# A change to a kernel

A Trainium2 kernel in raw Bass. Each change is traced through the code before it is run; then its result is given, and at the end why.

## The inputs

From the reference program:

~~~python
kernel_name = 'mk_vit_tower_d2_tok_img1024_r4_d17c4e'
~~~

The reference program's inputs, by name, type and shape:

~~~text
x: float32 [16, 3, 96, 96]
L0_tok_W: float32 [256, 768]
L0_tok_b: float32 [256]
L0_tok_cls_token: float32 [1, 1, 256]
L0_tok_pos_embed: float32 [1, 37, 256]
L0_attn_W_kv: float32 [256, 64]
L0_attn_g_kv: float32 [64]
L0_attn_W_kdec: float32 [64, 256]
L0_attn_W_vdec: float32 [64, 256]
L0_attn_W_q: float32 [256, 128]
L0_attn_W_qdec: float32 [128, 256]
L0_attn_W_krope: float32 [256, 512]
L0_attn_W_qrope: float32 [128, 512]
L0_attn_W_o: float32 [256, 256]
L0_ffn_shared_up: float32 [1, 256, 1024]
L0_ffn_shared_down: float32 [1, 1024, 256]
L0_ffn_routed_up: float32 [8, 256, 1024]
L0_ffn_routed_down: float32 [8, 1024, 256]
L0_ffn_router_w: float32 [256, 8]
L1_attn_w_in: float32 [256, 256]
L1_attn_w_x: float32 [256, 96]
L1_attn_w_dt: float32 [64, 256]
L1_attn_b_dt: float32 [256]
L1_attn_A_log: float32 [256, 16]
L1_attn_Dp: float32 [256]
L1_ffn_gate_weight: float32 [64, 256]
L1_ffn_e_bias: float32 [64]
L1_ffn_w1: float32 [64, 128, 256]
L1_ffn_w2: float32 [64, 256, 128]
L1_ffn_w3: float32 [64, 128, 256]
L1_ffn_shared_gate: float32 [256, 256]
L1_ffn_shared_up: float32 [256, 256]
L1_ffn_shared_down: float32 [256, 256]
~~~

## The kernel

This version passes the check below. Parts that the changes do not touch are left out, as marked.

~~~python
from contextlib import ExitStack
import numpy as np
import concourse.bass as bass
from concourse import mybir
F32 = mybir.dt.float32
BF16 = mybir.dt.bfloat16
ALU = mybir.AluOpType
ACT = mybir.ActivationFunctionType
AX = mybir.AxisListType
P = 128
B = 16
T = 37
NT = B * T
NTILE = -(-NT // P)
ROWS = [min(P, NT - P * t) for t in range(NTILE)]
NPAD = NTILE * P
HALF = NT // 2
D = 256
# ... lines 19 to 26 left out
GROUPS = [(g * GR, min(GR, NT - g * GR)) for g in range(-(-NT // GR))]
# ... lines 28 to 36 left out
TS = 192
# ... lines 38 to 48 left out
E1, F1 = 66, 128
NR1, NGRP, TOPG, TOPK = 64, 8, 4, 8
# ... lines 51 to 66 stand in the diff
REMOVED = -3e38
def vit_tower(nc, A, out):
    ctx = ExitStack()
    with ctx:
        def sb(name, shape, dt=F32):
            return ctx.enter_context(nc.sbuf_tensor(name, shape, dt))
        def sem(name):
            return ctx.enter_context(nc.semaphore(name))
        PS = ctx.enter_context(nc.psum_tensor("PS", [P, 8, 512], F32))
        h = sb("h", [P, NTILE, D])
        xn = sb("xn", [P, NTILE, D])
        xT = sb("xT", [P, 2, NPAD])
# ... lines 79 to 84 left out
        identb = sb("identb", [P, P], BF16)
# ... lines 86 to 88 left out
        before = sb("before", [P, 8, 8])
# ... lines 90 to 182 left out
        ITERS_AT, BIG_AT, BEFORE_LAST = NIT0, NIT0 + 1, NIT0 + 2
        items = sb("items", [1, BEFORE_LAST + SLOTS0], mybir.dt.int32)
# ... lines 185 to 201 left out
        inp3 = sb("inp3", [96, NT], BF16)
        a_neg = sb("a_neg", [P, 2, NS])
# ... lines 204 to 210 stand in the diff
        iota1 = sb("iota1", [P, TS])
        negslot = sb("negslot", [P, 1])
        tokens = sb("tokens", [P, NTILE + 1, 3], BF16)
        found = sb("found", [P, 2])
        idx_nxt = sb("idx_nxt", [P, 2], mybir.dt.uint32)
        idx_cur = sb("idx_cur", [P, 2, 2], mybir.dt.uint32)
        gate_cur = sb("gate_cur", [P, 2])
        xg = nc.dram_tensor("xg", (XROWS, XGW), F32, kind="Internal").ap()
        acc = [nc.dram_tensor(f"acc{q}", (XROWS, D), F32, kind="Internal").ap() for q in range(2)]
# ... lines 220 to 225 left out
        chosen = sb("chosen", [P, NTILE, NR1])
# ... lines 227 to 241 stand in the diff
        pos_in = sem("pos_in")
        attn_in = sem("attn_in")
        attn2_in = sem("attn2_in")
        route_in = sem("route_in")
# ... lines 246 to 295 left out
        sig_ready, choice_ready = sem("sig_ready"), sem("choice_ready")
        w1up_in = [sem(f"w1up_in{s}") for s in range(SLOTS1)]
        w1dn_in = [sem(f"w1dn_in{s}") for s in range(SLOTS1)]
        route1_mm, route1_step, lists_ready = sem("route1_mm"), sem("route1_step"), sem("lists_ready")
        gu_mm, silu_ready, hT_ready = sem("gu_mm"), sem("silu_ready"), sem("hT_ready")
        y1_mm, y1_taken, out_done = sem("y1_mm"), sem("y1_taken"), sem("out_done")
        items1_in, xg_in = sem("items1_in"), sem("xg_in")
        row_steps, oh_ready, l_mm, idx_ready = (sem(n) for n in ("row_steps", "oh_ready", "l_mm", "idx_ready"))
        xe1_in = [sem(f"xe1_in{q}") for q in range(2)]
        wsp_in = [sem(f"wsp_in{q}") for q in range(GROUP)]
# ... lines 306 to 314 stand in the diff
        def low_product(eng, n):
            if n in BY_POOL:
                eng.wait_ge(hcg_ready, sum(k <= n for k in BY_POOL))
            else:
                eng.wait_ge(hc_ready, sum(k not in BY_POOL for k in range(n + 1)))
        def out_bank(x, grp):
# ... lines 321 to 326 stand in the diff
                eng.wait_ge(xn_act, 2 * l + t - 1)
            else:
                eng.wait_ge(xn_ready, 3 * l + (3 if t == NTILE - 1 else t + 1))
        def normed_from(l, t):
            return h[:, t, :] if l < 3 else PS[:, t // 2, (t % 2) * D:(t % 2 + 1) * D]
        XT_BANK = (0, 2, 0, 3)
# ... lines 333 to 338 left out
        def _(sp):
# ... lines 340 to 350 left out
            for dst, name in ((wqa, "wqa"), (wqb, "wqb"), (ropeq, "ropeq"), (wkar, "wkar"), (wkbr, "wkbr")):
# ... lines 352 to 358 stand in the diff
                              (b_dt[:, :], "b_dt"), (a_log[:, :, :], "a_log"), (d_p[:, :], "d_p"),
# ... lines 360 to 367 left out
            part = NIT0 * TS // SLOTS0
            for s in range(SLOTS0):
                sp.dma_start(rows_by_expert[s * part:(s + 1) * part].rearrange("(p r) d -> p r d", p=P),
                             zeros[:, :].unsqueeze(1).broadcast_to([P, part // P, D])).then_inc(y_out[s], 16)
# ... lines 372 to 413 left out
            for t in range(NTILE):
                xn_landed(sp, 3, t)
                sp.dma_start(xg[t * P:t * P + ROWS[t], 0:D], xn[0:ROWS[t], t, :]).then_inc(xg_in, 16)
            def load_up(d, x, s):
                e = sp.value_load(lists[0:1, d], min_val=0, max_val=NR1 - 1)
                sp.wait_ge(gu_mm, x * 2 - 2)
                sp.dma_start(w1s[:, s, 0:W1U], A["w1"][e, :, 0:W1U]).then_inc(w1up_in[s], 16)
                return e
            def load_down(e, x, s):
                sp.wait_ge(y1_mm, x * 3 - 3)
                sp.dma_start(w1s[:, s, W1U:W1C], A["w1"][e, :, W1U:W1C]).then_inc(w1dn_in[s], 16)
            def load_sparse(i, q):
                e = sp.value_load(lists[0:1, bass.ds(i * GROUP + (SE + q), 1)], min_val=0, max_val=NR1 - 1)
# ... lines 427 to 457 stand in the diff
        WO_BANK = (6, 6, 6, 0, 1)
# ... lines 459 to 461 left out
        def _(pool):
# ... lines 463 to 545 left out
            def gather_items(half):
                for q in range(2):
                    nc.gpsimd.indirect_dma_start(
# ... lines 549 to 555 stand in the diff
            with pool.Fori(0, mixed) as i:
                for s in range(2):
                    hh = first_half(i, s)
                    pool.wait_ge(idx_ready, hh + 2)
                    passed()
                    gather_items(1 - s)
                    for q in range(2):
                        pool.wait_ge(ysp_ready, hh * 2 + (2 + q + 1))
                        pool.wait_ge(acc_done[q], hh * 16 + 16 * ZEROED)
                        passed()
                        nc.gpsimd.indirect_dma_start(
                            acc[q], bass.IndirectOffsetOnAxis(ap=idx_cur[:, s, q:q + 1], axis=0),
                            ysp[:, q, :], None, compute_op=ALU.add).then_inc(acc_done[q], 16)
# ... lines 569 to 576 stand in the diff
        def _(act):
            steps = [0]
            def link(ins):
                steps[0] += 1
                ins.then_inc(act_step, 1)
                act.wait_ge(act_step, steps[0])
            def layernorm(l):
# ... lines 584 to 587 left out
                for t in (2, 3):
                    nc.scalar.activation(xn[:, t, :], normed_from(l, t), ACT.Identity, bias=xshift[:, t:t + 1],
                                         scale=rstd[:, t:t + 1]).then_inc(xn_act, 1)
# ... lines 591 to 732 left out
            for p, (a, b) in enumerate(ROUTER_PARTS):
# ... lines 734 to 736 left out
                               PS[0:rows, 2 * p, 0:n * D]).then_inc(h_kept, 1)
# ... lines 738 to 747 stand in the diff
            act.sem_inc(ysp_ready, 2)
# ... lines 749 to 774 stand in the diff
            def step(ins):
                steps[0] += 1
                ins.then_inc(dve_step, 1)
            def settle():
                dve.wait_ge(dve_step, steps[0])
            def link(ins):
                step(ins)
                settle()
# ... lines 783 to 953 left out
            nc.vector.tensor_tensor(lg0[:, :, :], logits, over_e(r5), ALU.subtract).then_inc(route0_step, 1)
            dve.wait_ge(r0_exp, 1)
# ... lines 956 to 962 stand in the diff
            for tiles in EARLY:
# ... lines 964 to 1160 left out
            for t in range(NTILE - 1):
                scanned_stats(t)
# ... lines 1163 to 1172 stand in the diff
                    dve.wait_ge(y1_taken, x * 3 + (grp + 1))
                    for t in tiles:
                        y = PS[0:ROWS[t], out_bank(x, grp), (t % 2) * D:(t % 2 + 1) * D]
                        if gate is None:
                            last = nc.vector.tensor_tensor(h[0:ROWS[t], t, :], y, h[0:ROWS[t], t, :], ALU.add)
# ... lines 1178 to 1184 stand in the diff
                dve.wait_ge(sig_ready, p + 1)
                link(nc.vector.tensor_tensor(sfc[:, a:b, :], scores[:, a:b, :],
# ... lines 1187 to 1209 left out
            for t in range(NTILE):
                step(nc.vector.match_replace(tmp[:, t, :], top8[:, t, :], tmp[:, t, :], REMOVED))
# ... lines 1212 to 1239 stand in the diff
            link(nc.vector.tensor_scalar(r5[:, :], r5[:, :], 1e-20, None, ALU.add))
            link(nc.vector.reciprocal(r5[:, :], r5[:, :]))
# ... lines 1242 to 1245 left out
            dve.wait_ge(route1_mm, 6)
            earlier = PS[:, 7, 0:NTILE * NR1].rearrange("p (t e) -> p t e", t=NTILE)
            nc.vector.scalar_tensor_tensor(gates1[:, :, 1:NR1 + 1], earlier, float(CAP), scores[:, :, :],
                                           ALU.is_lt, ALU.mult).then_inc(choice_ready, 1)
# ... lines 1250 to 1253 left out
            dve.wait_ge(choice_ready, 2)
            dve.wait_ge(lists_ready, 1)
            def gate_of(at):
                col = dve.value_load(lists[0:1, at], min_val=0, max_val=NR1 + 1)
                return lambda t: gates1[0:ROWS[t], t, :][:, bass.ds(col, 1)]
            def match_items(at, hh):
                for q in range(2):
                    col = dve.value_load(lists[0:1, at(q)], min_val=0, max_val=NR1)
                    if q == 0 and hh is not None:
                        dve.wait_ge(l_mm, hh + 1)
                    nc.vector.tensor_tensor(
                        oh[:, q, :, :], iota1[:, 0:MC].unsqueeze(1).broadcast_to([P, NTILE, MC]),
# ... lines 1266 to 1272 stand in the diff
                                               ALU.add).then_inc(idx_ready, 1)
            add_output(1, None)
# ... lines 1275 to 1326 stand in the diff
            def keep_busy(bank, n):
                for _ in range(n):
                    mm(PS[:, bank, :], zerosb[:, 0:P], zerosb[:, :], start=True, stop=True)
            def transpose_xn(l, tiles, fill=0):
                for t in tiles:
                    xn_landed(pe, l, t)
                    for c in range(2):
                        bank, at = (XT_BANK[l] + c, t) if t < NTILE - 1 else (XT_BANK[l] + 2, c)
# ... lines 1335 to 1341 left out
            def half(n):
                return slice(n * HALF, (n + 1) * HALF)
# ... lines 1344 to 1515 left out
            project_out(4)
# ... lines 1517 to 1523 stand in the diff
                for c in range(2):
                    last = mm(PS[:, 7, 8 * t:8 * t + 8], xT[:, c, t * P:(t + 1) * P], rw0[:, c, :], start=c == 0, stop=c == 1)
# ... lines 1526 to 1687 left out
            for bank in range(3):
                pe.wait_ge(hc_ready, NS - len(BY_POOL) + (1, 2, 2)[bank])
                add_to_y(hc[:, 3 + (NS - 1) % 3, :], 1, ((0, 1), (2, 3), (4,))[bank]).then_inc(yscan_mm, 1)
            keep_busy(7, 13)
            transpose_xn(3, range(NTILE - 1), 3)
            for p, (a, b) in enumerate(ROUTER_PARTS):
                for t in range(a, b):
# ... lines 1695 to 1698 left out
                    for c in range(2):
# ... lines 1700 to 1725 stand in the diff
            pe.wait_ge(h_kept, 3)
            expert_up(0)
            pe.wait_ge(sig_ready, 2)
            for bank in range(4, 7):
                mm(PS[:, bank, :], zerosb[:, 0:P], zerosb[:, :], start=True, stop=True, skip_group_check=True)
            keep_busy(7, 3)
# ... lines 1732 to 1750 stand in the diff
                for s in range(t):
                    mm(PS[:, 7, NR1 * t:NR1 * (t + 1)], onesb[:, :], chosenb[:, s, :], start=s == 0, stop=False)
# ... lines 1753 to 1772 stand in the diff
                pe.wait_ge(wsp_in[2 * s + q], i * 16 + 16)
                pe.wait_ge(xeT1_ready, hh * 2 + (q + 1))
                for j in range(2):
                    for c in range(2):
                        w = (2 * j + c) * F1
                        last = mm(PS[:, 6 + q, (2 + j) * MC:(3 + j) * MC], wsp[:, 2 * s + q, w:w + F1],
                                  xeT1[:, q, c * MC:(c + 1) * MC], start=c == 0, stop=c == 1)
                last.then_inc(su_mm, 1)
            def sparse_down(hh, s, q):
                pe.wait_ge(hTs_ready, hh * 2 + (q + 1))
                mm(PS[:, 6 + q, 0:D], hTs[:, q, :], wsp[:, 2 * s + q, W1U:W1C], start=True, stop=True).then_inc(sy_mm, 1)
            pe.sem_inc(sy_mm, GROUP)
            for s in range(2):
                x = 2 + s
                pe.wait_ge(w1up_in[s], 32)
# ... lines 1788 to 1829 stand in the diff
    r = np.arange(GR)
    ok = (r[:, None] // T == r[None, :] // T) & (r[None, :] <= r[:, None])
# ... lines 1832 to 1845 left out
    before = np.broadcast_to(np.tril(np.ones((8, 8), f), -1), (P, 8, 8))
    valid = (np.arange(NPAD) < NT).astype(f).reshape(NTILE, P).T
    e = np.arange(NR1, dtype=f)
    tokens = np.zeros((P, NTILE + 1, 3), f)
    tokens[:, :, 0] = np.arange(P)[:, None]
# ... lines 1851 to 1857 stand in the diff
                numbers=np.stack([e, e + 1, np.ones(NR1, f)], 1),
                ident=np.eye(P, dtype=f), identb=np.eye(P, dtype=f).astype(bf),
# ... lines 1860 to 1878 left out
    I = {k: np.asarray(v) for k, v in inputs.items()}
# ... lines 1880 to 1885 left out
    at = np.minimum(np.arange(NPAD), NT - 1) % T
# ... lines 1887 to 1932 left out
~~~

## The check

Each version is built for the chip and then run in the instruction-level simulator with its race detector on. The run must end, and the outputs must be finite and agree with the reference within bounds. A version can fail by a data race, a semaphore race, a deadlock, NaN or inf, wrong values, a read of memory that it has not written, or a refusal by the build. The simulator fills memory that was never written with NaN and refuses most reads of bytes that still belong to an earlier tile.

## Change 1, to the kernel above

~~~diff
--- before.py
+++ after.py
@@ -51,16 +51,20 @@
 CAP = 256
 SCALE1 = 2.5
 SLOTS1 = 2
-ND1, NS1 = 40, 72
-NLIST = ND1 + NS1
+NDF, NDS, NS1 = 40, 40, 88
+NLIST = NDF + NDS + NS1
 MC = 128
-PAIRS_MAX = ND1 // 2
+LOOPS_MAX = 20
 GROUP = 4
 XGW = D + NR1 + 2
 XROWS = 768
-DCOL, SCOL, DE, SE = 1, 1 + ND1, 1 + NLIST, 1 + NLIST + ND1
+FCOL, HCOL, SCOL = 1, 1 + NDF, 1 + NDF + NDS
+FE, HE, SE = FCOL + NLIST, HCOL + NLIST, SCOL + NLIST
 LA_AT = 1 + 2 * NLIST
-LT_AT = LA_AT + 1
+LB_AT, LT_AT = LA_AT + 1, LA_AT + 2
+FIRST = 384
+PARTS1 = ((0, FIRST), (FIRST, NT - FIRST))
+N_AT, RANK_AT, COLS_AT, SUMS_AT = 500, 502, 0, 176
 ZEROED = 2
 W1U = 2 * 2 * F1
 W1C = W1U + D
@@ -204,7 +208,7 @@
         zerosb = sb("zerosb", [P, 512], BF16)
         w1s = sb("w1s", [P, SLOTS1, W1C])
         (silu_g, hT1, posm1, xe1, xeT1, ysp, hTs, sgs, acc_sb) = views(
-            (P, (2, HALF)), (P, (SLOTS1, NT)), (P, (NTILE, NR1 + 1)), (P, (2, 2, XGW)), (P, (2, 2 * MC)), (P, (2, D)),
+            (P, (2, FIRST)), (P, (SLOTS1, NT)), (P, (NTILE, NR1 + 1)), (P, (2, 2, XGW)), (P, (2, 2 * MC)), (P, (2, D)),
             (P, (2, MC)), (P, (2, MC)), (P, (2, NTILE, D)))
         wsp = w0dn[:, :, :, :].rearrange("p s f d -> p (s f d)")[:, 0:GROUP * W1C].rearrange("p (q w) -> p q w", q=GROUP)
         oh = sb("oh", [P, 2, NTILE, MC], BF16)
@@ -227,15 +231,17 @@
         chosenb = sb("chosenb", [P, NTILE, NR1], BF16)
         gates1 = sb("gates1", [P, NTILE, NR1 + 2])
         validb = sb("validb", [P, NTILE], BF16)
-        upto = sb("upto", [NR1, NR1], BF16)
+        early_b = sb("early_b", [P, NTILE, 2], BF16)
+        upto = sb("upto", [NR1, NR1])
         place = sb("place", [NR1, NS1])
         numbers = sb("numbers", [NR1, 3])
-        active = sb("active", [NR1, 2])
-        activeb = sb("activeb", [NR1, 2], BF16)
-        upto_n = sb("upto_n", [NR1, 2])
+        kept = sb("kept", [NR1, 1])
+        dense = sb("dense", [NR1, 2])
+        active = sb("active", [NR1, 3])
+        rank_n = sb("rank_n", [NR1, 3])
         onehot = sb("onehot", [NR1, NLIST])
-        pairs_f = sb("pairs_f", [1, 2])
-        loops_f = sb("loops_f", [1, 2])
+        sums_f = sb("sums_f", [1, 4])
+        loops_f = sb("loops_f", [1, 3])
         counts = sb("counts", [1, 2])
         lists = sb("lists", [1, LT_AT + 1], mybir.dt.int32)
         patch_in = [sem(f"patch_in{k}") for k in range(KP)]
@@ -306,9 +312,9 @@
         t_mm, xeT1_ready, su_mm, ssilu_ready = (sem(n) for n in ("t_mm", "xeT1_ready", "su_mm", "ssilu_ready"))
         hTs_ready, sy_mm, ysp_ready = (sem(n) for n in ("hTs_ready", "sy_mm", "ysp_ready"))
         acc_done = [sem(f"acc_done{q}") for q in range(2)]
-        acc_in, acc_added = sem("acc_in"), sem("acc_added")
+        acc_in, acc_added = [sem(f"acc_in{q}") for q in range(2)], sem("acc_added")
         block = ctx.enter_context(nc.Block())
-        YG = [(0, 1), (2, 3), (4,)]
+        YG = [(0, 1), (2,), (3, 4)]
         BY_POOL = (2, 4, 6, 8, 10, 12)
         def rows_landed(eng, n):
             eng.wait_ge(cb_in[n % 2 if n >= 2 else 0], 16 * (n // 2 + (n % 2 == 0)) if n >= 2 else 16)
@@ -321,6 +327,8 @@
             return 6 if grp == 2 and isinstance(x, int) and x < 2 else (4, 5, 4)[grp]
         def first_half(i, s):
             return i * 2 + s
+        def loop_ends(eng):
+            return [eng.value_load(lists[0:1, at:at + 1], min_val=1, max_val=LOOPS_MAX) for at in (LA_AT, LB_AT, LT_AT)]
         LN_PARTS = ((0, 4), (4, NTILE))
         def xn_landed(eng, l, t):
             if t in (2, 3):
@@ -352,7 +360,7 @@
                 sp.dma_start(dst, A[name]).then_inc(attn2_in, 16)
             for dst, name in ((rw0[:, :, :], "rw0"), (gw1[:, :, :], "gw1"), (e_bias[:, :], "e_bias"),
                               (before[:, :, :], "before"), (onesb[:, :], "onesb"), (upperb[:, :], "upperb"),
-                              (validb[:, :], "validb"), (upto[:, :], "upto"), (place[:, :], "place"),
+                              (validb[:, :], "validb"), (early_b[:, :, :], "early_b"), (upto[:, :], "upto"), (place[:, :], "place"),
                               (numbers[:, :], "numbers")):
                 sp.dma_start(dst, A[name]).then_inc(route_in, 16)
             for dst, name in ((w_in[:, :, :], "w_in"), (w_x[:, :, :], "w_x"), (w_dt[:, :], "w_dt"),
@@ -427,31 +435,30 @@
                 sp.wait_ge(sy_mm, i * GROUP + (q + 1))
                 sp.dma_start(wsp[:, q, :], A["w1"][e]).then_inc(wsp_in[q], 16)
             sp.wait_ge(route1_step, 3)
-            first = [load_up(slice(DE + s, DE + s + 1), 2 + s, s) for s in range(SLOTS1)]
+            first = [load_up(slice(FE + s, FE + s + 1), 2 + s, s) for s in range(SLOTS1)]
             for s in range(SLOTS1):
                 load_down(first[s], 2 + s, s)
             sp.wait_ge(lists_ready, 1)
-            mixed = sp.value_load(lists[0:1, LA_AT:LA_AT + 1], min_val=1, max_val=NR1 // GROUP)
-            total = sp.value_load(lists[0:1, LT_AT:LT_AT + 1], min_val=2, max_val=PAIRS_MAX - 1)
+            wide, mixed, total = loop_ends(sp)
             sp.wait_ge(choice_ready, 2)
             sp.dma_start(xg[0:4 * P, D:XGW].rearrange("(t p) e -> p t e", p=P), gates1[:, 0:4, :]).then_inc(xg_in, 16)
             sp.dma_start(xg[4 * P:NT, D:XGW], gates1[0:ROWS[4], 4, :]).then_inc(xg_in, 16)
-            with sp.Fori(0, mixed) as i:
+            def load_experts(i, at, items):
                 for s in range(SLOTS1):
                     x = i * 2 + (4 + s)
-                    e = load_up(bass.ds(i * 2 + (DE + 2 + s), 1), x, s)
-                    for q in range(2):
-                        load_sparse(i, 2 * s + q)
+                    e = load_up(bass.ds(at(i, s), 1), x, s)
+                    if items:
+                        for q in range(2):
+                            load_sparse(i, 2 * s + q)
                     load_down(e, x, s)
+            with sp.Fori(0, wide) as i:
+                load_experts(i, lambda i, s: i * 2 + (FE + 2 + s), True)
+            with sp.Fori(wide, mixed) as i:
+                load_experts(i, lambda i, s: (i - wide) * 2 + (HE + s), True)
             with sp.Fori(mixed, total) as i:
-                for s in range(SLOTS1):
-                    x = i * 2 + (4 + s)
-                    e = load_up(bass.ds(i * 2 + (DE + 2 + s), 1), x, s)
-                    load_down(e, x, s)
+                load_experts(i, lambda i, s: (i - wide) * 2 + (HE + s), False)
             for t in range(NTILE):
-                if t == 0:
-                    sp.wait_ge(acc_added, 3)
-                sp.wait_ge(y1_taken, total * (3 * SLOTS1) + (12 + t // 2 + 1))
+                sp.wait_ge(acc_added, 2 + t // 2 + 1)
                 sp.dma_start(out[t * P:t * P + ROWS[t], :], h[0:ROWS[t], t, :]).then_inc(out_done, 16)
             sp.wait_ge(out_done, 16 * NTILE)
         KV_BANK = (0, 6, 7, 5, 1)
@@ -549,7 +556,7 @@
                         xe1[:, half, q, :], None, xg,
                         bass.IndirectOffsetOnAxis(ap=idx_nxt[:, q:q + 1], axis=0)).then_inc(xe1_in[q], 16)
             pool.wait_ge(lists_ready, 1)
-            mixed = pool.value_load(lists[0:1, LA_AT:LA_AT + 1], min_val=1, max_val=NR1 // GROUP)
+            _, mixed, _ = loop_ends(pool)
             pool.wait_ge(xg_in, ROWS_IN + 16 * (1 + NTILE + 2))
             pool.wait_ge(idx_ready, 1)
             gather_items(0)
@@ -569,8 +576,8 @@
             for q in range(2):
                 pool.wait_ge(acc_done[q], mixed * 32 + 16 * ZEROED)
                 passed()
-                pool.dma_start(acc_sb[:, q, 0:4, :], acc[q][0:4 * P, :].rearrange("(t p) d -> p t d", p=P)).then_inc(acc_in, 16)
-                pool.dma_start(acc_sb[0:ROWS[4], q, 4, :], acc[q][4 * P:NT, :]).then_inc(acc_in, 16)
+                pool.dma_start(acc_sb[:, q, 0:4, :], acc[q][0:4 * P, :].rearrange("(t p) d -> p t d", p=P)).then_inc(acc_in[q], 16)
+                pool.dma_start(acc_sb[0:ROWS[4], q, 4, :], acc[q][4 * P:NT, :]).then_inc(acc_in[q], 16)
             for q in range(2):
                 pool.wait_ge(xe1_in[q], mixed * 32 + 16)
         @block.scalar
@@ -738,10 +745,15 @@
                 act.wait_ge(route1_mm, p + 1)
                 nc.scalar.activation(scores[:, a:b, :].rearrange("p t e -> p (t e)"), PS[:, 7 - p, 0:(b - a) * NR1],
                                      ACT.Sigmoid).then_inc(sig_ready, 1)
+            def silu_part(x, part, bank, n, c0, width):
+                act.wait_ge(gu_mm, x * 2 + n)
+                return nc.scalar.activation(silu_g[:, part, 0:width], PS[:, bank, 0:width], ACT.Silu)
             def silu_of(x, halves=(0, 1)):
                 for n in halves:
-                    act.wait_ge(gu_mm, x * 2 + (n + 1))
-                    nc.scalar.activation(silu_g[:, n, :], PS[:, 2 * n, 0:HALF], ACT.Silu).then_inc(silu_ready, 1)
+                    c0, width = PARTS1[n]
+                    silu_part(x, n, 2 * n, n + 1, c0, width).then_inc(silu_ready, 1)
+            def silu_of_first(x, s):
+                silu_part(x, s, 2 * s, 2, 0, FIRST).then_inc(silu_ready, 2)
             def keep_items(hh, q):
                 act.wait_ge(t_mm, hh * 2 + (q + 1))
                 nc.scalar.copy(xeT1[:, q, :], PS[:, 6 + q, 0:2 * MC]).then_inc(xeT1_ready, 1)
@@ -749,26 +761,34 @@
             for x in range(4):
                 silu_of(x)
             act.wait_ge(lists_ready, 1)
-            mixed = act.value_load(lists[0:1, LA_AT:LA_AT + 1], min_val=1, max_val=NR1 // GROUP)
-            total = act.value_load(lists[0:1, LT_AT:LT_AT + 1], min_val=2, max_val=PAIRS_MAX - 1)
-            with act.Fori(0, mixed) as i:
+            wide, mixed, total = loop_ends(act)
+            def finish_items(hh):
+                for q in range(2):
+                    act.wait_ge(su_mm, hh * 2 + (q + 1))
+                    nc.scalar.activation(sgs[:, q, :], PS[:, 6 + q, 2 * MC:3 * MC], ACT.Silu).then_inc(ssilu_ready, 1)
+                for q in range(2):
+                    act.wait_ge(sy_mm, hh * 2 + (GROUP + q + 1))
+                    act.wait_ge(acc_done[q], hh * 16 + 16 * ZEROED)
+                    nc.scalar.activation(ysp[:, q, :], PS[:, 6 + q, 0:D], ACT.Copy,
+                                         scale=gate_cur[:, q:q + 1]).then_inc(ysp_ready, 1)
+            with act.Fori(0, wide) as i:
                 for s in range(2):
                     hh = first_half(i, s)
                     silu_of(i * 2 + (4 + s), (0,))
                     keep_items(hh, 0)
                     silu_of(i * 2 + (4 + s), (1,))
                     keep_items(hh, 1)
-                    for q in range(2):
-                        act.wait_ge(su_mm, hh * 2 + (q + 1))
-                        nc.scalar.activation(sgs[:, q, :], PS[:, 6 + q, 2 * MC:3 * MC], ACT.Silu).then_inc(ssilu_ready, 1)
-                    for q in range(2):
-                        act.wait_ge(sy_mm, hh * 2 + (GROUP + q + 1))
-                        act.wait_ge(acc_done[q], hh * 16 + 16 * ZEROED)
-                        nc.scalar.activation(ysp[:, q, :], PS[:, 6 + q, 0:D], ACT.Copy,
-                                             scale=gate_cur[:, q:q + 1]).then_inc(ysp_ready, 1)
+                    finish_items(hh)
+            with act.Fori(wide, mixed) as i:
+                for s in range(2):
+                    hh = first_half(i, s)
+                    keep_items(hh, 0)
+                    silu_of_first(i * 2 + (4 + s), s)
+                    keep_items(hh, 1)
+                    finish_items(hh)
             with act.Fori(mixed, total) as i:
                 for s in range(2):
-                    silu_of(i * 2 + (4 + s))
+                    silu_of_first(i * 2 + (4 + s), s)
         @block.vector
         def _(dve):
             steps = [0]
@@ -956,7 +976,7 @@
             link(nc.vector.tensor_reduce(r5[:, :], lg0[:, :, :], AX.X, ALU.add))
             link(nc.vector.reciprocal(r5[:, :], r5[:, :]))
             link(nc.vector.tensor_tensor(p0[:, :, :], lg0[:, :, :], over_e(r5), ALU.mult))
-            dve.wait_ge(route_in, 10 * 16)
+            dve.wait_ge(route_in, 11 * 16)
             rank_of(p0[:, :, :])
             nc.vector.scalar_tensor_tensor(chosen0b[:, :, :], rank[:, :, :], float(K0), over_e(validb), ALU.is_lt,
                                            ALU.mult).then_inc(route0_step, 1)
@@ -1163,10 +1183,15 @@
             layernorm(3, lambda: scanned_stats(NTILE - 1))
             def hidden(x, slot, halves=(0, 1)):
                 for n in halves:
+                    c0, width = PARTS1[n]
                     dve.wait_ge(silu_ready, x * 2 + (n + 1))
-                    nc.vector.tensor_tensor(hT1[:, slot, n * HALF:(n + 1) * HALF], silu_g[:, n, :], PS[:, 2 * n + 1, 0:HALF],
+                    nc.vector.tensor_tensor(hT1[:, slot, c0:c0 + width], silu_g[:, n, 0:width], PS[:, 2 * n + 1, 0:width],
                                             ALU.mult).then_inc(hT_ready, 1)
-            def add_output(x, gate, grps=(0, 1, 2)):
+            def hidden_first(x, s):
+                dve.wait_ge(silu_ready, x * 2 + 2)
+                nc.vector.tensor_tensor(hT1[:, s, 0:FIRST], silu_g[:, s, 0:FIRST], PS[:, 2 * s + 1, 0:FIRST],
+                                        ALU.mult).then_inc(hT_ready, 2)
+            def add_output(x, gate, grps=(0, 1, 2), first=False):
                 for grp in grps:
                     tiles = YG[grp]
                     dve.wait_ge(y1_mm, x * 3 + (grp + 1))
@@ -1178,7 +1203,7 @@
                         else:
                             last = nc.vector.scalar_tensor_tensor(h[0:ROWS[t], t, :], y, gate(t), h[0:ROWS[t], t, :],
                                                                   ALU.mult, ALU.add)
-                    last.then_inc(y1_taken, 1)
+                    last.then_inc(y1_taken, 2 if first and grp == 1 else 1)
             dve.wait_ge(h_kept, 3)
             dve.sem_inc(y1_taken, 6)
             for p, (a, b) in enumerate(ROUTER_PARTS):
@@ -1212,28 +1237,41 @@
             settle()
             nc.vector.tensor_scalar(chosenb[:, :, :], tmp[:, :, :], REMOVED, None, ALU.is_equal).then_inc(choice_ready, 1)
             dve.wait_ge(route1_mm, 3)
-            of_expert = PS[0:NR1, 7, 320:321]
-            step(nc.vector.tensor_scalar(active[:, 1:2], of_expert, 0.0, None, ALU.is_gt))
-            link(nc.vector.tensor_scalar(active[:, 0:1], of_expert, float(MC), None, ALU.is_gt))
-            link(nc.vector.tensor_tensor(active[:, 1:2], active[:, 1:2], active[:, 0:1], ALU.subtract))
-            nc.vector.tensor_copy(activeb[:, :], active[:, :]).then_inc(route1_step, 1)
+            of_expert, of_early = PS[0:NR1, 7, N_AT:N_AT + 1], PS[0:NR1, 7, N_AT + 1:N_AT + 2]
+            step(nc.vector.tensor_scalar(kept[:, :], of_expert, float(CAP), None, ALU.min))
+            link(nc.vector.tensor_scalar(dense[:, 0:1], of_expert, float(MC), None, ALU.is_gt))
+            step(nc.vector.tensor_tensor(dense[:, 1:2], of_early, kept[:, :], ALU.is_ge))
+            link(nc.vector.scalar_tensor_tensor(active[:, 2:3], of_expert, 0.0, dense[:, 0:1], ALU.is_gt, ALU.subtract))
+            step(nc.vector.tensor_tensor(active[:, 1:2], dense[:, 1:2], dense[:, 0:1], ALU.mult))
+            nc.vector.scalar_tensor_tensor(active[:, 0:1], dense[:, 1:2], 0.5, dense[:, 0:1], ALU.is_lt,
+                                           ALU.mult).then_inc(route1_step, 1)
+            dve.wait_ge(route1_step, 1)
+            settle()
             dve.wait_ge(route1_mm, 4)
-            link(nc.vector.tensor_copy(upto_n[:, :], PS[0:NR1, 7, 321:323]))
-            nc.vector.tensor_scalar(onehot[:, 0:ND1], place[:, 0:ND1], upto_n[:, 0:1], active[:, 0:1], ALU.is_equal, ALU.mult)
-            nc.vector.tensor_scalar(onehot[:, ND1:NLIST], place[:, :], upto_n[:, 1:2], active[:, 1:2], ALU.is_equal,
-                                    ALU.mult).then_inc(route1_step, 1)
+            link(nc.vector.tensor_copy(rank_n[:, :], PS[0:NR1, 7, RANK_AT:RANK_AT + 3]))
+            at = 0
+            for k, n in enumerate((NDF, NDS, NS1)):
+                last = nc.vector.tensor_scalar(onehot[:, at:at + n], place[:, 0:n], rank_n[:, k:k + 1], active[:, k:k + 1],
+                                               ALU.is_equal, ALU.mult)
+                if k < 2:
+                    step(last)
+                at += n
+            last.then_inc(route1_step, 1)
             dve.wait_ge(route1_mm, 5)
-            cols = PS[0:1, 7, 323:323 + NLIST]
-            nc.vector.tensor_scalar(lists[:, DE:DE + NLIST], cols, -1.0, 0.0, ALU.add, ALU.max).then_inc(route1_step, 1)
+            cols = PS[0:1, 7, COLS_AT:COLS_AT + NLIST]
+            nc.vector.tensor_scalar(lists[:, FE:FE + NLIST], cols, -1.0, 0.0, ALU.add, ALU.max).then_inc(route1_step, 1)
             step(nc.vector.memset(lists[:, 0:1], NR1 + 1))
-            step(nc.vector.tensor_copy(lists[:, DCOL:DCOL + NLIST], cols))
-            n_at = 323 + NLIST
-            step(nc.vector.tensor_reduce(pairs_f[:, 0:1], PS[0:1, 7, n_at:n_at + PAIRS_MAX], AX.X, ALU.add))
-            link(nc.vector.tensor_reduce(pairs_f[:, 1:2], PS[0:1, 7, n_at + PAIRS_MAX:n_at + PAIRS_MAX + NS1 // GROUP], AX.X, ALU.add))
-            link(nc.vector.tensor_scalar(loops_f[:, 0:1], pairs_f[:, 1:2], 1.0, 1.0, ALU.max, ALU.add))
-            link(nc.vector.scalar_tensor_tensor(loops_f[:, 1:2], pairs_f[:, 0:1], -1.0, loops_f[:, 0:1], ALU.add, ALU.max))
-            step(nc.vector.tensor_scalar(lists[:, LA_AT:LA_AT + 1], loops_f[:, 0:1], -1.0, None, ALU.add))
-            nc.vector.tensor_copy(lists[:, LT_AT:LT_AT + 1], loops_f[:, 1:2]).then_inc(lists_ready, 1)
+            step(nc.vector.tensor_copy(lists[:, FCOL:FCOL + NLIST], cols))
+            at = SUMS_AT
+            for k, n in enumerate((NDF // 2, NDS // 2, NS1 // GROUP)):
+                step(nc.vector.tensor_reduce(sums_f[:, k:k + 1], PS[0:1, 7, at:at + n], AX.X, ALU.add))
+                at += n
+            settle()
+            link(nc.vector.tensor_scalar(loops_f[:, 0:1], sums_f[:, 0:1], -1.0, 1.0, ALU.add, ALU.max))
+            step(nc.vector.scalar_tensor_tensor(loops_f[:, 1:2], loops_f[:, 0:1], 1.0, sums_f[:, 2:3], ALU.add, ALU.max))
+            link(nc.vector.tensor_tensor(sums_f[:, 3:4], loops_f[:, 0:1], sums_f[:, 1:2], ALU.add))
+            link(nc.vector.scalar_tensor_tensor(loops_f[:, 2:3], loops_f[:, 1:2], 1.0, sums_f[:, 3:4], ALU.add, ALU.max))
+            nc.vector.tensor_copy(lists[:, LA_AT:LT_AT + 1], loops_f[:, :]).then_inc(lists_ready, 1)
             hidden(1, 1)
             link(nc.vector.scalar_tensor_tensor(scores[:, :, :], tmp[:, :, :], REMOVED, scores[:, :, :], ALU.is_equal, ALU.mult))
             link(nc.vector.tensor_reduce(r5[:, :], scores[:, :, :], AX.X, ALU.add))
@@ -1266,7 +1304,7 @@
                         posm1[:, :, bass.ds(col, 1)].broadcast_to([P, NTILE, MC]), ALU.is_equal).then_inc(oh_ready, 1)
             def rows_of_items(n):
                 dve.wait_ge(l_mm, n)
-                got = PS[:, 5, 0:6].rearrange("p (q c) -> p q c", q=2)
+                got = PS[:, 7, 0:6].rearrange("p (q c) -> p q c", q=2)
                 nc.vector.tensor_reduce(found[:, :], got[:, :, 0:2], AX.X, ALU.add).then_inc(row_steps, 1)
                 dve.wait_ge(row_steps, n * 2 - 1)
                 nc.vector.scalar_tensor_tensor(idx_nxt[:, :], got[:, :, 2], negslot[:, 0:1], found[:, :], ALU.mult,
@@ -1275,52 +1313,71 @@
             hidden(2, 0)
             dve.wait_ge(items1_in, 3 * 16)
             match_items(lambda q: slice(SCOL + q, SCOL + q + 1), None)
-            it = gate_of(slice(1, 2))
+            it = gate_of(slice(FCOL, FCOL + 1))
             add_output(2, it, (0,))
-            before_it, it = it, gate_of(slice(2, 3))
+            before_it, it = it, gate_of(slice(FCOL + 1, FCOL + 2))
             rows_of_items(1)
             hidden(3, 1, (0,))
             add_output(2, before_it, (1, 2))
             hidden(3, 1, (1,))
             add_output(3, it, (0,))
-            mixed = dve.value_load(lists[0:1, LA_AT:LA_AT + 1], min_val=1, max_val=NR1 // GROUP)
-            total = dve.value_load(lists[0:1, LT_AT:LT_AT + 1], min_val=2, max_val=PAIRS_MAX - 1)
-            with dve.Fori(0, mixed) as i:
+            wide, mixed, total = loop_ends(dve)
+            def match_next(i, s):
+                match_items(lambda q: bass.ds(i * GROUP + (SCOL + 2 * s + 2 + q), 1), first_half(i, s))
+            def take_rows(i, s):
+                hh = first_half(i, s)
+                for q in range(2):
+                    dve.wait_ge(acc_done[q], hh * 16 + 16 * (ZEROED - 1))
+                dve.wait_ge(idx_ready, hh + 1)
+                nc.vector.tensor_copy(idx_cur[:, s, :], idx_nxt[:, :]).then_inc(row_steps, 1)
+                dve.wait_ge(row_steps, hh * 2 + 2)
+                rows_of_items(hh + 2)
+            def hidden_items(i, s):
+                hh = first_half(i, s)
+                for q in range(2):
+                    col = dve.value_load(lists[0:1, bass.ds(i * GROUP + (SCOL + 2 * s + q), 1)], min_val=0, max_val=NR1)
+                    dve.wait_ge(ssilu_ready, hh * 2 + (q + 1))
+                    nc.vector.tensor_copy(gate_cur[:, q:q + 1], xe1[:, s, q, bass.ds(col + D, 1)])
+                    nc.vector.tensor_tensor(hTs[:, q, :], sgs[:, q, :], PS[:, 6 + q, 3 * MC:4 * MC], ALU.mult).then_inc(hTs_ready, 1)
+            with dve.Fori(0, wide) as i:
                 for s in range(2):
-                    hh, x = first_half(i, s), i * 2 + (4 + s)
-                    match_items(lambda q: bass.ds(i * GROUP + (SCOL + 2 * s + 2 + q), 1), hh)
-                    before_it, it = gate_of(bass.ds(i * 2 + (2 + s), 1)), gate_of(bass.ds(i * 2 + (3 + s), 1))
+                    x = i * 2 + (4 + s)
+                    match_next(i, s)
+                    before_it, it = gate_of(bass.ds(i * 2 + (FCOL + 1 + s), 1)), gate_of(bass.ds(i * 2 + (FCOL + 2 + s), 1))
                     hidden(x, s, (0,))
                     add_output(i * 2 + (3 + s), before_it, (1, 2))
                     hidden(x, s, (1,))
-                    for q in range(2):
-                        dve.wait_ge(acc_done[q], hh * 16 + 16 * (ZEROED - 1))
-                    dve.wait_ge(idx_ready, hh + 1)
-                    nc.vector.tensor_copy(idx_cur[:, s, :], idx_nxt[:, :]).then_inc(row_steps, 1)
-                    dve.wait_ge(row_steps, hh * 2 + 2)
-                    rows_of_items(hh + 2)
-                    for q in range(2):
-                        col = dve.value_load(lists[0:1, bass.ds(i * GROUP + (SCOL + 2 * s + q), 1)], min_val=0, max_val=NR1)
-                        dve.wait_ge(ssilu_ready, hh * 2 + (q + 1))
-                        nc.vector.tensor_copy(gate_cur[:, q:q + 1], xe1[:, s, q, bass.ds(col + D, 1)])
-                        nc.vector.tensor_tensor(hTs[:, q, :], sgs[:, q, :], PS[:, 6 + q, 3 * MC:4 * MC], ALU.mult).then_inc(hTs_ready, 1)
+                    take_rows(i, s)
+                    hidden_items(i, s)
                     add_output(x, it, (0,))
-            with dve.Fori(mixed, total) as i:
+            it = gate_of(bass.ds(wide * 2 + (FCOL + 1), 1))
+            add_output(wide * 2 + 3, it, (1, 2))
+            def gate_of_first(i, s):
+                return gate_of(bass.ds((i - wide) * 2 + (HCOL + s), 1))
+            with dve.Fori(wide, mixed) as i:
                 for s in range(2):
                     x = i * 2 + (4 + s)
-                    before_it, it = gate_of(bass.ds(i * 2 + (2 + s), 1)), gate_of(bass.ds(i * 2 + (3 + s), 1))
-                    hidden(x, s, (0,))
-                    add_output(i * 2 + (3 + s), before_it, (1, 2))
-                    hidden(x, s, (1,))
-                    add_output(x, it, (0,))
-            it = gate_of(bass.ds(total * 2 + 2, 1))
-            dve.wait_ge(y1_taken, total * 6 + 13)
-            for q in range(2):
-                dve.wait_ge(acc_in, 64)
-                nc.vector.tensor_tensor(h[:, 0:4, :], h[:, 0:4, :], acc_sb[:, q, 0:4, :], ALU.add).then_inc(acc_added, 1)
-                nc.vector.tensor_tensor(h[0:ROWS[4], 4, :], h[0:ROWS[4], 4, :], acc_sb[0:ROWS[4], q, 4, :], ALU.add).then_inc(acc_added, 1)
-                dve.wait_ge(acc_added, 2 * (q + 1))
-            add_output(total * 2 + 3, it, (1, 2))
+                    match_next(i, s)
+                    it = gate_of_first(i, s)
+                    take_rows(i, s)
+                    hidden_first(x, s)
+                    hidden_items(i, s)
+                    add_output(x, it, (0, 1), True)
+            with dve.Fori(mixed, total) as i:
+                its = [gate_of_first(i, s) for s in range(2)]
+                for s in range(2):
+                    hidden_first(i * 2 + (4 + s), s)
+                for s in range(2):
+                    add_output(i * 2 + (4 + s), its[s], (0, 1), True)
+            dve.wait_ge(y1_taken, total * 6 + 15)
+            dve.wait_ge(acc_in[0], 32)
+            nc.vector.tensor_tensor(h[:, 0:4, :], h[:, 0:4, :], acc_sb[:, 0, 0:4, :], ALU.add).then_inc(acc_added, 1)
+            nc.vector.tensor_tensor(h[0:ROWS[4], 4, :], h[0:ROWS[4], 4, :], acc_sb[0:ROWS[4], 0, 4, :], ALU.add).then_inc(acc_added, 1)
+            dve.wait_ge(acc_added, 2)
+            dve.wait_ge(acc_in[1], 32)
+            for t in (0, 2):
+                nc.vector.tensor_tensor(h[:, t:t + 2, :], h[:, t:t + 2, :], acc_sb[:, 1, t:t + 2, :], ALU.add).then_inc(acc_added, 1)
+            nc.vector.tensor_tensor(h[0:ROWS[4], 4, :], h[0:ROWS[4], 4, :], acc_sb[0:ROWS[4], 1, 4, :], ALU.add).then_inc(acc_added, 1)
         @block.tensor
         def _(pe):
             mm = nc.tensor.matmul
@@ -1517,7 +1574,7 @@
             keep_busy(7, 5)
             transpose_xn(1, range(NTILE - 1), 1)
             transpose_xn(1, (NTILE - 1,), 2)
-            pe.wait_ge(route_in, 10 * 16)
+            pe.wait_ge(route_in, 11 * 16)
             for t in range(NTILE):
                 if t in (0, NTILE - 1):
                     need_xT(1, t // (NTILE - 1))
@@ -1700,26 +1757,28 @@
                         last = mm(PS[:, 7 - p, NR1 * (t - a):NR1 * (t - a + 1)], xT[:, c, t * P:(t + 1) * P], gw1[:, c, :],
                                   start=c == 0, stop=c == 1)
                 last.then_inc(route1_mm, 1)
-            def expert_up_part(s, n, j):
+            def expert_up_part(s, n, j, bank=None, done=1):
+                c0, width = PARTS1[n]
                 for c in range(2):
                     w = (2 * j + c) * F1
-                    last = mm(PS[:, 2 * n + j, 0:HALF], w1s[:, s, w:w + F1], xT[:, c, half(n)], start=c == 0, stop=c == 1)
+                    last = mm(PS[:, (2 * n if bank is None else bank) + j, 0:width], w1s[:, s, w:w + F1], xT[:, c, c0:c0 + width],
+                              start=c == 0, stop=c == 1)
                 if j == 1:
-                    last.then_inc(gu_mm, 1)
+                    last.then_inc(gu_mm, done)
             def expert_up(s, halves=(0, 1)):
                 for n in halves:
                     for j in range(2):
                         expert_up_part(s, n, j)
-            def expert_down(s, x, grps=(0, 1, 2)):
+            def expert_down(s, x, grps=(0, 1, 2), first=False):
                 for grp in grps:
                     tiles = YG[grp]
-                    pe.wait_ge(hT_ready, x * 2 + (1 if grp == 0 else 2))
+                    pe.wait_ge(hT_ready, x * 2 + (2 if grp == 2 or first else 1))
                     pe.wait_ge(y1_taken, x * 3 + ((grp + 1) if isinstance(x, int) and x < 2 else (3, 2, 4)[grp]))
                     for t in tiles:
                         last = mm(PS[0:ROWS[t], out_bank(x, grp), (t % 2) * D:(t % 2 + 1) * D],
                                   hT1[:, s, t * P:t * P + ROWS[t]], w1s[:, s, 4 * F1:4 * F1 + D],
                                   start=not (isinstance(x, int) and x < 2), stop=True, skip_group_check=True)
-                    last.then_inc(y1_mm, 1)
+                    last.then_inc(y1_mm, 2 if first and grp == 1 else 1)
             for x in range(2):
                 pe.wait_ge(w1up_in[x], 16)
                 pe.wait_ge(w1dn_in[x], 16)
@@ -1732,19 +1791,20 @@
             expert_down(0, 0)
             pe.wait_ge(choice_ready, 1)
             for t in range(NTILE):
-                last = mm(PS[0:NR1, 7, 320:321], chosenb[:, t, :], validb[:, t:t + 1], start=t == 0, stop=t == NTILE - 1)
+                last = mm(PS[0:NR1, 7, N_AT:N_AT + 2], chosenb[:, t, :], early_b[:, t, :], start=t == 0, stop=t == NTILE - 1)
             last.then_inc(route1_mm, 1)
             expert_up_part(1, 0, 0)
             pe.wait_ge(route1_step, 1)
-            mm(PS[0:NR1, 7, 321:323], upto[:, :], activeb[:, :], start=True, stop=True).then_inc(route1_mm, 1)
+            mm(PS[0:NR1, 7, RANK_AT:RANK_AT + 3], upto[:, :], active[:, :], start=True, stop=True).then_inc(route1_mm, 1)
             expert_up_part(1, 0, 1)
             pe.wait_ge(route1_step, 2)
-            n_at = 323 + NLIST
-            mm(PS[0:1, 7, 323:n_at], numbers[:, 1:2], onehot[:, :], start=True, stop=True)
-            mm(PS[0:1, 7, n_at:n_at + PAIRS_MAX], numbers[:, 2:3],
-               onehot[:, 0:ND1].rearrange("p (i s) -> p i s", s=2)[:, :, 0], start=True, stop=True)
-            mm(PS[0:1, 7, n_at + PAIRS_MAX:n_at + PAIRS_MAX + NS1 // GROUP], numbers[:, 2:3],
-               onehot[:, ND1:NLIST].rearrange("p (i s) -> p i s", s=GROUP)[:, :, 0], start=True, stop=True).then_inc(route1_mm, 1)
+            mm(PS[0:1, 7, COLS_AT:COLS_AT + NLIST], numbers[:, 1:2], onehot[:, :], start=True, stop=True)
+            at, begin = SUMS_AT, 0
+            for n, w in ((NDF, 2), (NDS, 2), (NS1, GROUP)):
+                last = mm(PS[0:1, 7, at:at + n // w], numbers[:, 2:3],
+                          onehot[:, begin:begin + n].rearrange("p (i s) -> p i s", s=w)[:, :, 0], start=True, stop=True)
+                at, begin = at + n // w, begin + n
+            last.then_inc(route1_mm, 1)
             expert_up(1, (1,))
             pe.wait_ge(lists_ready, 1)
             for t in range(NTILE):
@@ -1753,20 +1813,22 @@
                 last = mm(PS[:, 7, NR1 * t:NR1 * (t + 1)], upperb[:, :], chosenb[:, t, :], start=t == 0, stop=True)
             last.then_inc(route1_mm, 1)
             expert_down(1, 1)
-            mixed = pe.value_load(lists[0:1, LA_AT:LA_AT + 1], min_val=1, max_val=NR1 // GROUP)
-            total = pe.value_load(lists[0:1, LT_AT:LT_AT + 1], min_val=2, max_val=PAIRS_MAX - 1)
+            wide, mixed, total = loop_ends(pe)
             def transpose_rows(hh, s, q):
                 pe.wait_ge(xe1_in[q], hh * 16 + 16)
                 pe.wait_ge(ysp_ready, hh * 2 + (q + 1))
                 for c in range(2):
                     last = nc.tensor.transpose(PS[:, 6 + q, c * MC:(c + 1) * MC], xe1[:, s, q, c * P:(c + 1) * P], ident[:, :])
                 last.then_inc(t_mm, 1)
-            def find_rows(x, n):
-                pe.wait_ge(y1_taken, x * 3 + 2)
+            def find_rows(n):
+                if isinstance(n, int) and n == 1:
+                    pe.wait_ge(choice_ready, 2)
+                else:
+                    pe.wait_ge(idx_ready, n - 1)
                 for q in range(2):
                     pe.wait_ge(oh_ready, n * 2 + (q - 1))
                     for t in range(NTILE + 1):
-                        last = mm(PS[:, 5, 3 * q:3 * q + 3], oh[:, q, t, :] if t < NTILE else identb[:, :], tokens[:, t, :],
+                        last = mm(PS[:, 7, 3 * q:3 * q + 3], oh[:, q, t, :] if t < NTILE else identb[:, :], tokens[:, t, :],
                                   start=t == 0, stop=t == NTILE)
                 last.then_inc(l_mm, 1)
             def sparse_up(i, hh, s, q):
@@ -1788,42 +1850,54 @@
                 expert_up(s, (0,))
                 if s == 1:
                     pe.wait_ge(items1_in, 3 * 16)
-                    find_rows(x - 1, 1)
+                    find_rows(1)
                     pe.wait_ge(hT_ready, 2 * (x - 1) + 2)
                 expert_up(s, (1,))
                 if s == 1:
-                    pe.wait_ge(idx_ready, 1)
                     expert_down(1 - s, x - 1, (1, 2))
                 pe.wait_ge(w1dn_in[s], 32)
                 expert_down(s, x, (0,))
-            with pe.Fori(0, mixed) as i:
+            with pe.Fori(0, wide) as i:
                 for s in range(2):
                     hh, x = first_half(i, s), i * 2 + (4 + s)
                     pe.wait_ge(w1up_in[s], i * 16 + 48)
                     expert_up(s, (0,))
-                    pe.wait_ge(idx_ready, hh + 1)
                     expert_down(1 - s, i * 2 + (3 + s), (1, 2))
                     transpose_rows(hh, s, 0)
                     expert_up(s, (1,))
                     transpose_rows(hh, s, 1)
-                    find_rows(x, hh + 2)
+                    find_rows(hh + 2)
                     for q in range(2):
                         sparse_up(i, hh, s, q)
                     pe.wait_ge(w1dn_in[s], i * 16 + 48)
                     expert_down(s, x, (0,))
                     for q in range(2):
                         sparse_down(hh, s, q)
+            expert_down(1, wide * 2 + 3, (1, 2))
+            with pe.Fori(wide, mixed) as i:
+                for s in range(2):
+                    hh, x = first_half(i, s), i * 2 + (4 + s)
+                    pe.wait_ge(w1up_in[s], i * 16 + 48)
+                    expert_up_part(s, 0, 0, 2 * s)
+                    transpose_rows(hh, s, 0)
+                    expert_up_part(s, 0, 1, 2 * s, 2)
+                    transpose_rows(hh, s, 1)
+                    find_rows(hh + 2)
+                    for q in range(2):
+                        sparse_up(i, hh, s, q)
+                    pe.wait_ge(w1dn_in[s], i * 16 + 48)
+                    expert_down(s, x, (0,), True)
+                    for q in range(2):
+                        sparse_down(hh, s, q)
+                    expert_down(s, x, (1,), True)
             with pe.Fori(mixed, total) as i:
                 for s in range(2):
-                    x = i * 2 + (4 + s)
                     pe.wait_ge(w1up_in[s], i * 16 + 48)
-                    expert_up(s, (0,))
-                    pe.wait_ge(idx_ready, mixed * 2 + 1)
-                    expert_down(1 - s, i * 2 + (3 + s), (1, 2))
-                    expert_up(s, (1,))
+                    for j in range(2):
+                        expert_up_part(s, 0, j, 2 * s, 2)
+                for s in range(2):
                     pe.wait_ge(w1dn_in[s], i * 16 + 48)
-                    expert_down(s, x, (0,))
-            expert_down(SLOTS1 - 1, total * 2 + 3, (1, 2))
+                    expert_down(s, i * 2 + (4 + s), (0, 1), True)
 def shape_constants():
     bf = np.dtype("bfloat16")
     f = np.float32
@@ -1851,7 +1925,9 @@
     tokens[:, :NTILE, 1] = P * np.arange(NTILE) - NT
     tokens[:, NTILE, 1] = NT
     tokens[:, :NTILE, 2] = 1
-    return dict(validb=valid.astype(bf), upto=np.triu(np.ones((NR1, NR1), f)).astype(bf),
+    early = (np.arange(NPAD) < FIRST).astype(f).reshape(NTILE, P).T
+    return dict(validb=valid.astype(bf), upto=np.triu(np.ones((NR1, NR1), f)),
+                early_b=np.stack([valid, early], 2).astype(bf),
                 place=np.ascontiguousarray(np.broadcast_to(np.arange(1, NS1 + 1, dtype=f), (NR1, NS1))),
                 iota1=np.ascontiguousarray(np.broadcast_to(np.arange(1, TS + 1, dtype=f), (P, TS))),
                 negslot=-np.arange(MC, dtype=f).reshape(P, 1), tokens=tokens.astype(bf),
~~~

### Trace

1. Hunks in order.
 - Constants: lists become full (NDF 40), early-dense (NDS 40) and sparse (NS1 88), so NLIST is 168. FIRST is 384, PARTS1 is (0,384),(384,208), and bank 7 columns move.
 - Buffers: `silu_g` widens to 2x384; `early_b`, `kept`, `dense`, `rank_n`, `sums_f` are new; `upto` becomes fp32.
 - `acc_in` becomes two semaphores, YG becomes (0,1),(2,),(3,4), and `loop_ends` is new.
 - SP: an 11th route load, three load loops, output waits on `acc_added`.
 - Pool: `acc_in[q]`.
 - ACT: `silu_of_first`, three loops.
 - DVE: `hidden_first`, new list building, three loops, new tail.
 - PE: new parts, `find_rows` moved to bank 7, three loops.
 - Host constants.

2. Route loads. The printed tuple holds rw0, gw1, e_bias, before, onesb, upperb, validb, early_b, upto, place, numbers: 11, matching both `11 * 16` waits. `early_b` is stacked as [P, NTILE, 2] in bf16, `upto` as fp32. Shapes and dtypes agree.

3. Is the bank 7 layout disjoint? COLS is 0..167, SUMS is 176..237 (20+20+22), N is 500..501, RANK is 502..504; all lie below 512. The old sigmoid input there is released by `pe.wait_ge(sig_ready, 2)`. Each `start=True` clears only written bits over the bank, and every earlier group is finished, so no partial sum is lost.

4. Bank 7 hand-offs. PE writes N (route1_mm 3); DVE reads it and links the last reading op before the op that raises route1_step 1. PE writes RANK only after that, DVE waits for 4. `rank_n` is copied and linked before route1_step 2, then PE writes COLS and SUMS (5). DVE reads all of them before `lists_ready`, after which PE writes the `earlier` counts. No two engines meet in the bank.

5. DVE operands. `dense[:, 0:1]` is linked before `active[:, 2:3]` reads it; `dense[:, 1:2]` is stepped and settled by the next link. `active` is covered by `dve.wait_ge(route1_step, 1)` and `settle()`. `sums_f` is settled before `loops_f`; `sums_f[:, 3:4]` is linked before its read. PE matmuls now pair fp32 with fp32 (`upto`, `active`) and bf16 with bf16 (`chosenb`, `early_b`). Each vector op has one PSUM tensor.

6. Does the classification keep the arithmetic? `kept` is min(count, 256). If early count is at least `kept`, the first 256 chosen tokens all lie below 384, so skipping tiles 3 and 4 drops only zero gates (`earlier` is_lt CAP). Active columns are dense-not-early, dense-early and count>0 minus dense. They partition the experts with count>0.

7. Can the lists overflow? 592*8 = 4736 choices, so at most 36 experts exceed 128; sparse is at most 64. wide = max(ceil(nF/2)-1, 1) ≤ 17; mixed = max(wide+1, ceil(nS/4)) ≤ 18; total ≤ 19 = max(mixed+1, wide+ceil(nH/2)). LOOPS_MAX 20 holds. Sparse column at i=19, s=1, q=1 is offset 81 < 88. Early-list offset (i-wide)*2+s stays at most 35. Empty places give column 0, as the former scheme did; the fill of that gate column is left out.

8. Gate indices. x=2 uses FCOL, x=3 uses FCOL+1, the wide loop uses i*2+FCOL+1+s and +2+s. After it, x=2*wide+3 uses wide*2+FCOL+1 = x-1. Consistent.

9. Two parts. Tile 2 ends at 384, so groups 0 and 1 need part 0 only, and `(2 if grp == 2 or first else 1)` says so. Group 2 puts tile 3 at columns 256..511 and tile 4 at 0..255 of bank 6 or 4: disjoint. For x<2, banks 4..6 were prepared whole and read through the same `out_bank`.

10. y1 counts. After x=1, `y1_taken` is 6+3 = 9, in general 3x+6 after x. Group 0 of the next x waits 3x+3: everything before is taken. Group 1 waits 3x+2: bank 5 is taken, also after a +2 step from 3x+1 to 3x+3. Group 2 reuses bank 4 at 3x+4, after group 0 is added. `first` raises 1 then 2, so three per expert still. The last x is 2*total+3, giving total*6+15, the tail's wait.

11. Do banks 0..3 get overwritten while read? In the wide loop up part 0 follows a down that waited hT_ready 2(x-1)+1; part 1 follows group 2's 2(x-1)+2. Before the second loop `expert_down(1, wide*2+3, (1, 2))` waits for both parts, so bank pair 0,1 is free. Later, pair 2s was last used by x-2, whose down waited for 2(x-2)+2. `silu_g[:, s]` and `hT1[:, s]` follow the same chain: `gu_mm` behind that down, and y1_mm in `add_output`.

12. Weights. `load_up` waits gu_mm 2x-2, exactly x-2 complete with either +1+1 or +2; `load_down` waits y1_mm 3x-3, likewise. Tail-loop PE does both ups first: SP's load_up(x+1) stands behind load_down(x), needing only x-2, from the trip before. No cycle.

13. `find_rows` drops its y1_taken wait and the two `idx_ready` waits before downs. Those guarded bank 5. In bank 7, n=1 waits choice_ready 2 and oh_ready 1; the `oh` writer follows the DVE readers of the counts in issue order, and VectorE is strict FIFO. Lines 1250-1253 are left out. For n=hh+2, `idx_ready` ≥ hh+1 means the former rows were read.

14. Middle loop, hh=2*wide. PE: up j0, transpose 0, up j1 (gu +2), transpose 1, find rows, sparse up, down 0, sparse down, down 1. ACT: keep 0, silu, keep 1, finish. DVE: match, take rows, hidden, hidden items, add. Transpose 0 needs xe1_in from the gather of the previous half and ysp_ready; take_rows needs l_mm hh+2, which PE reaches without `hidden_first`; down 0 needs hidden, earlier adds and w1dn_in; hidden items, which sparse down needs, precede the adds. It advances.

15. Does `idx_nxt` get overwritten under a gather? l_mm hh+2 follows PE's xe1_in wait for the previous gather. `idx_cur[:, s]` waits acc_done for hh-1 halves plus zeroing, which covers its use at hh-2. `gate_cur` is rewritten after ssilu_ready, later on ACT than its previous reads.

16. Tail. Each `acc_in[q]` gets 32 and is awaited at 32, so one half cannot stand for the other. acc_added reaches 2, then 3 (tiles 0,1), 4 (tiles 2,3), 5 (tile 4); SP waits 3,3,4,4,5. All h updates precede these in DVE order.

17. Space. `silu_g` adds 704 bytes, the rest under 1 KiB; the arena behind `views` is left out, so no total can be formed.

18. Weighing: no printed line yields a fault. The riskiest new access is the `find_rows` write to bank 7 columns 0..5, closed by `pe.wait_ge(idx_ready, n - 1)` and choice_ready 2. The remaining risk is in the unseen arena and unseen waits. The version is expected to pass.

Verdict before the run: it passes the check (chance of passing: 83 in 100).

### Result

The version failed with a data race.

~~~text
PsumBankConflict: PSUM bank conflict (core 0): Activation READ(PS) and the earlier PE WRITE(PS) both use PSUM bank 7, partitions 0-31, and nothing orders them: the earlier instruction is PE instruction #1442 and engine Activation is only synchronized with PE instructions through #1430.
Prior Instruction I-5792 :  PE Matmult out=[dt.float32@PS_set+3587:[[4096, 128], [1, 3]]] in=[dt.bfloat16@tokens_set+15:[[18, 128], [1, 3]], dt.bfloat16@identb_set:[[128, 128], [1, 128]]] start_tensor_calc=False stop_tensor_calc=True tile_size=(128, 128) tile_position=(0, 0)  update:S[l_mm]++1
Current Instruction I-1797 : ACT TensorCopy wait:S[t_mm]>=R[Activation_tmp_1794] out=[dt.float32@scratch_set+3821:[[22528, 128], [1, 256]]] in=[dt.float32@PS_set+3584:[[4096, 128], [1, 256]]]  update:S[xeT1_ready]++1
~~~

## Trying a fix

PS offset 3587 is 7*512 + 3: the last `find_rows` matmul for q=1, PE #1442. ACT's TensorCopy reads 256 columns from 3584, which is `keep_items` with q=1. ACT is synchronized through #1430, exactly the twelve `find_rows` matmuls earlier, so its `t_mm` wait covers only the transposes. Moving `find_rows` to bank 7 set this off: `transpose_rows` with q=1 fills columns 0..255 there, and columns 0..5 are overwritten before the copy is known to be done. `idx_ready` at n-1 orders only the former reduction. `find_rows` needs `xeT1_ready` at 2*(hh+1), which is n*2-2. The same slip follows: `sparse_up` with q=1 writes bank 7 while `rows_of_items` may read `got`, so it needs `idx_ready` at hh+2. Waits inside both helpers serve both loops and keep bank 5 free.

~~~diff
--- before.py
+++ after.py
@@ -1826,4 +1826,5 @@
                 else:
                     pe.wait_ge(idx_ready, n - 1)
+                    pe.wait_ge(xeT1_ready, n * 2 - 2)
                 for q in range(2):
                     pe.wait_ge(oh_ready, n * 2 + (q - 1))
@@ -1835,4 +1836,6 @@
                 pe.wait_ge(wsp_in[2 * s + q], i * 16 + 16)
                 pe.wait_ge(xeT1_ready, hh * 2 + (q + 1))
+                if q == 1:
+                    pe.wait_ge(idx_ready, hh + 2)
                 for j in range(2):
                     for c in range(2):
~~~

The copy now precedes the row search, and the reduction precedes `sparse_up` in bank 7. The next transposes follow the gather, hence `idx_ready`. Neither wait closes a cycle: ACT reaches both copies from earlier PE work, and DVE raises `idx_ready` in `take_rows`, before `hidden_items` needs `sparse_up`. The remaining risk is a second fault behind the first, in the new loops, the tail or left-out lines. Chance of passing: 80 in 100.

The patched version passed the check.

The run confirms that the two waits suffice in the simulator; the patched version was not run on a chip. They cure the fault. The `sparse_up` wait was not tested alone, so its need rests on the code. Given up: overlap of the row search with the copies, and of `sparse_up` for q=1 with the reduction. "keep bank 5 free" holds only of the row search: `out_bank` still puts group 1 there.

## Why change 1 failed

The message applies a rule that the Trainium skill's PSUM page states: two engines may not use one bank and quadrant at once, and hardware does not arbitrate. Before the change, `find_rows` wrote bank 5, apart from the transposes; `y1_taken` and `idx_ready` guarded it. A run on a chip could go wrong (none was made), depending on timing: a collision error, or columns 0 to 5 of the transposed items overwritten before the copy.

The trace in hindsight. Step 13 failed. It compared the new location only with the old bank 5 guards and the earlier route counts, then closed on "For n=hh+2, `idx_ready` ≥ hh+1 means the former rows were read", as if bank 7 were otherwise idle in the loops. It also miscounted: the diff removes three `idx_ready` waits before downs (`1`, `hh + 1` and `mixed * 2 + 1`), not two.

Step 14 even listed "transpose 1, find rows" without computing 6 + q = 7 for q = 1. The printed `keep_items` and `transpose_rows` showed the overlap.

The trace also missed a second pair, DVE's read of `got` against `sparse_up` for q = 1. No message named it; the patched version orders it too.

Step 18 named the right access but closed it with waits that say nothing about ACT's copy in the same half. Its "no printed line yields a fault" was false, since every line of the fault is printed.

To carry over. When a change moves a PSUM result to another bank, expand every computed bank index such as `6 + q` and list all users of that bank that could run at the same time. Then check that waits, direct or through a chain, order each pair of accesses by different engines that share a quadrant of the bank, even where columns are disjoint.
